# A change to a kernel

A Trainium2 kernel in raw Bass. Each change is traced through the code before it is run; then its result is given, and at the end why.

## The inputs

From the reference program:

~~~python
kernel_name = 'mk_hybrid_d1_jaxref_r4_a3fcd7'
~~~

The reference program's inputs, by name, type and shape:

~~~text
L0_attn_a_hidden_states: float32 [8, 512, 256]
L0_attn_a_Wq: float32 [256, 256]
L0_attn_a_bq: float32 [256]
L0_attn_a_Wk: float32 [256, 256]
L0_attn_a_bk: float32 [256]
L0_attn_a_Wv: float32 [256, 256]
L0_attn_a_bv: float32 [256]
L0_attn_a_Wo: float32 [256, 256]
L0_attn_a_bo: float32 [256]
L0_attn_b_conv_w: float32 [256, 1, 4]
L0_attn_b_conv_b: float32 [256]
L0_attn_b_x_proj_dt_w: float32 [64, 256]
L0_attn_b_dt_proj_w: float32 [256, 64]
L0_attn_b_dt_proj_b: float32 [256]
L0_attn_b_B_proj_w: float32 [16, 256]
L0_attn_b_C_proj_w: float32 [16, 256]
L0_attn_b_A_log: float32 [256, 16]
L0_attn_b_D_param: float32 [256]
L0_ffn_router_w: float32 [256, 8]
L0_ffn_w1: float32 [8, 256, 512]
L0_ffn_w3: float32 [8, 256, 512]
L0_ffn_w2: float32 [8, 512, 256]
~~~

## The kernel

This version passes the check below. Parts that the changes do not touch are left out, as marked.

~~~python
from contextlib import ExitStack
import concourse.bass as bass
from concourse import mybir
F32 = mybir.dt.float32
BF16 = mybir.dt.bfloat16
I32 = mybir.dt.int32
ALU = mybir.AluOpType
ACT = mybir.ActivationFunctionType
AX = mybir.AxisListType
P = 128
B, S, H = 8, 512, 256
NH, HD = 16, 16
T = B * S
NT = T // P
QT = S // P
HC = H // P
E, F = 8, 512
# ... lines 18 to 25 stand in the diff
MTILES = ROUTED // P + E - 1
MTILES += MTILES % 2
SPARE = MTILES - ROUTED // P
ROWS = E * CAP + SPARE * P
LB = 4
RB = 8
NS, RANK, TAPS = 16, 64, 4
BCR = 2 * NS
MASKED = -1e30
BIG = 3.0e38
LN_EXP = 'natural_log_exp_and_others'
MAGIC = 12582912.0
CF_ID, CF_TRI, CF_ONE = 0, P, 2 * P
CF_IOTA = 3 * P
CF_FRESH = CF_IOTA + QT * E
CF_REGION = CF_FRESH + QT * E
CF_PART = CF_REGION + E
CF_TB = CF_PART + 1
CF_N = CF_TB + MTILES * E
CB_ID, CB_MT, CB_MR, CB_SEL = 0, 128, 256, 384
CB_N = CB_SEL + BCR * P
def rows(v, n):
    return v.rearrange("(a n) -> a n", a=1).to_broadcast([P, n])
def build_attention(nc, sems, x, cf, cb, d, eps, way, rest, x_rest):
    ident = cf[:, CF_ID:CF_ID + P]
    ident_b = cb[:, CB_ID:CB_ID + P]
    mask_t = cb[:, CB_MT:CB_MT + P]
    mask_r = cb[:, CB_MR:CB_MR + P]
    KOFF = [0, 512, 896, 1152]
    PTW = 1280
    HG = 32
    with ExitStack() as ctx:
        def sb(name, shape, dt=F32):
            return ctx.enter_context(nc.sbuf_tensor(name, shape, dt))
        def ps(name, shape):
            return ctx.enter_context(nc.psum_tensor(name, shape, F32))
        used = []
        def sem(name):
            used.append(sems.enter_context(nc.semaphore(name)))
            return used[-1]
        wqkvo = sb("wqkvo", [P, 4, HC, H])
        qkbias = sb("qkbias", [P, 4])
        vbias = sb("vbias", [P, H])
        obias = sb("obias", [P, H])
        stats = sb("at_stats", [P, QT, 6])
        mv = sb("at_mv", [P, QT, 2])
        lnvar = sb("at_lnvar", [P, QT])
        rstd = sb("at_rstd", [P, QT])
        pause = sb("at_pause", [P, 1])
        xh = sb("at_xh", [P, QT, H])
        xT = sb("at_xT", [P, HC, S])
        qk32 = sb("qk32", [P, 4, S])
        parts = sb("parts", [P, SPLITS, 4, S], BF16)
        KS = [sb(f"KS{i}", [MROWS, NH, S], BF16) for i in range(2)]
        QS = [sb(f"QS{i}", [MROWS, NH, S], BF16) for i in range(2)]
        V = [sb(f"V{i}", [P, QT, NH, HG]) for i in range(2)]
        rowmax = sb("rowmax", [P, QT, NH])
        m32 = sb("m32", [NH, S])
        mparts = sb("mparts", [NH, SPLITS, S], BF16)
        probs = [sb(f"probs{i}", [P, PTW]) for i in range(4)]
        recip = sb("recip", [P, 2, QT, 4])
        oT = sb("oT", [P, S])
        attn = sb("attn", [P, QT, H])
        attnT = sb("attnT", [P, HC, S])
        scr = nc.dram_tensor("qk_parts", [2, SPLITS, 4, P, S], BF16).ap()
        sc = [ps(f"sc{i}", [P, 512]) for i in range(3)]
        mx = [ps(f"mx{i}", [P, 512]) for i in range(2)]
        O = ps("O", [P, 512])
        misc = [ps(f"misc{i}", [P, 512]) for i in range(2)]
        w_in = sem("w_in")
        ones_set = sem("ones_set")
        stat_done = sem("stat_done")
        var_ready = sem("var_ready")
        ln_done = sem("ln_done")
        rstd_ready = sem("rstd_ready")
        xh_ready = sem("xh_ready")
        xT_psum = sem("xT_psum")
        xT_ready = sem("xT_ready")
        qk_psum = sem("qk_psum")
        qk_evac = sem("qk_evac")
        qk_rest1 = sem("qk_rest1")
# ... lines 107 to 113 stand in the diff
        mx_read = sem("mx_read")
        mT_psum = sem("mT_psum")
        mT_evac = sem("mT_evac")
        m_rest1 = sem("m_rest1")
        m_part2 = sem("m_part2")
        m_part3 = sem("m_part3")
        m_stacked = sem("m_stacked")
        sc_psum = sem("sc_psum")
        exp_done = sem("exp_done")
        pv_done = sem("pv_done")
        oT_evac = sem("oT_evac")
        o_turned = sem("o_turned")
        recip_done = sem("recip_done")
        o_read = sem("o_read")
        aT_psum = sem("aT_psum")
        aT_evac = sem("aT_evac")
        wo_psum = sem("wo_psum")
        wo_sum = sem("wo_sum")
        wo_evac = sem("wo_evac")
        NW = 7
        way.begin(sems, ctx, [misc[1], misc[0]], misc[0], attnT)
        def schedule(eng, norm, project, values, maxima, attend):
            for b in range(2):
                norm(b)
                project(b, b)
                values(b, b)
            maxima(0, 0)
            attend(0, 0, True, True)
            with eng.Fori(0, (B - 4) // 2) as it:
                for par in range(2):
                    attend(2 * it + 1 + par, 1 - par, True, True)
            attend(B - 3, 1, True, True)
            attend(B - 2, 0, True, False)
            attend(B - 1, 1, False, False)
# ... lines 148 to 153 stand in the diff
            if slot < FIRST_SLOT:
                return range(0)
            a = (slot - FIRST_SLOT) * PER_SLOT
            return range(a, min(a + PER_SLOT, len(units)))
        block = ctx.enter_context(nc.Block())
        @block.sync
        def _(sp):
            for i, w in enumerate(("Wq", "Wk", "Wv", "Wo")):
                sp.dma_start(wqkvo[:, i], d[w].rearrange("(c p) n -> p c n", p=P)).then_inc(w_in, 16)
            sp.dma_start(qkbias[:, :], d["bqk"]).then_inc(w_in, 16)
            sp.dma_start(vbias[:, :], rows(d["bv"], H)).then_inc(w_in, 16)
            sp.dma_start(obias[:, :], rows(d["bo"], H)).then_inc(w_in, 16)
# ... lines 166 to 187 stand in the diff
                    sp.dma_start(QS[par][KROWS + s:KROWS + s + 1], mparts[:, s, :]).then_inc(m_stacked, 16)
            def norm(b):
                pass
            def project(b, par):
                store_parts(b, par)
                stack(b, par)
            def values(b, par):
                pass
            def attend(b, par, nxt, more):
                if nxt:
                    maxima(b + 1, 1 - par)
                if more:
                    store_parts(b + 2, par)
                    stack(b + 2, par)
            schedule(sp, norm, project, values, maxima, attend)
        @block.gpsimd
        def _(pool):
            def norm(b):
                pass
            def project(b, par):
                pass
            def values(b, par):
                pass
            def maxima(b, par):
                pool.wait_ge(mT_evac, b + 1)
                nc.gpsimd.tensor_tensor(m32[:, :], m32[:, :], mparts[:, 0, :], ALU.subtract).then_inc(m_rest1, 1)
                pool.wait_ge(m_part2, b + 1)
                nc.gpsimd.tensor_tensor(mparts[:, 2, :], m32[:, :], mparts[:, 1, :], ALU.subtract).then_inc(m_part3, 1)
            def attend(b, par, nxt, more):
                if not isinstance(b, int) or b >= 1:
                    way.scatter(pool, b - 1, 1 - par)
                if nxt:
                    maxima(b + 1, 1 - par)
            way.start_pool(pool)
            schedule(pool, norm, project, values, maxima, attend)
            way.scatter(pool, B - 1, (B - 1) % 2)
        @block.scalar
        def _(act):
            def norm(b):
                act.wait_ge(var_ready, b + 1)
                nc.scalar.activation(lnvar[:, :], mv[:, :, 1], ACT.Ln, bias=eps[:, 0:1]).then_inc(ln_done, 1)
                act.wait_ge(ln_done, b + 1)
                nc.scalar.activation(rstd[:, :], lnvar[:, :], ACT.Exp, scale=-0.5).then_inc(rstd_ready, 1)
            def turned(b):
                for c in range(HC):
                    act.wait_ge(xT_psum, HC * b + c + 1)
                    nc.scalar.copy(xT[:, c, :], misc[1 - c][:, :]).then_inc(xT_ready, 1)
            def queries_keys(b, js):
                if not isinstance(b, int) or b >= 1:
                    act.wait_ge(qk_part3, b)
                    act.wait_ge(parts_out, 16 * b)
                for j in js:
                    act.wait_ge(qk_psum, 4 * b + j + 1)
                    nc.scalar.activation(parts[:, 0, j, :], misc[1 - j % 2][:, :], ACT.Identity, bias=qkbias[:, j:j + 1])
                    nc.scalar.activation(qk32[:, j, :], misc[1 - j % 2][:, :], ACT.Identity, bias=qkbias[:, j:j + 1]).then_inc(qk_evac, 1)
            def project(b, par):
                turned(b)
                queries_keys(b, range(4))
            def values(b, par):
                pass
            def first_part(b):
                act.wait_ge(mT_psum, b + 1)
                if not isinstance(b, int) or b >= 1:
                    act.wait_ge(m_stacked, 16 * SPLITS * b)
                nc.scalar.mul(mparts[:, 0, :], misc[0][0:NH, :], -1.0)
                nc.scalar.mul(m32[:, :], misc[0][0:NH, :], -1.0).then_inc(mT_evac, 1)
            def second_part(b):
                act.wait_ge(m_rest1, b + 1)
                nc.scalar.copy(mparts[:, 1, :], m32[:, :]).then_inc(m_part2, 1)
            def maxima(b, par):
                first_part(b)
                second_part(b)
            def group_out(b, g):
                act.wait_ge(pv_done, NH * b + 4 * g + 4)
                if g or not isinstance(b, int) or b >= 1:
                    act.wait_ge(o_turned, NH // 4 * b + g)
                nc.scalar.copy(oT[:, :], O[:, :]).then_inc(oT_evac, 1)
            def attend(b, par, nxt, more):
                for h in range(NH):
                    if h >= 4 or not isinstance(b, int) or b >= 1:
                        act.wait_ge(pv_done, NH * b + h - 3)
                    for n, (c0, c1) in enumerate(((0, 512), (512, 896), (896, 1280))):
                        act.wait_ge(sc_psum, 3 * (NH * b + h) + n + 1)
                        nc.scalar.activation(probs[h % 4][:, c0:c1], sc[n][:, 0:c1 - c0], ACT.Exp,
                                             scale=HD ** -0.5).then_inc(exp_done, 1)
# ... lines 273 to 287 left out
                    if nxt and h == MAXIMA_SLOT:
                        first_part(b + 1)
                    if nxt and h == MAXIMA_SLOT + 1:
                        second_part(b + 1)
                group_out(b, NH // 4 - 1)
# ... lines 293 to 301 left out
        def _(dve):
# ... lines 303 to 321 left out
            def values(b, par):
                if not isinstance(b, int) or b >= 2:
                    dve.wait_ge(pv_done, NH * (b - 1))
                for n in range(2):
                    dve.wait_ge(v_psum, 2 * b + n + 1)
                    nc.vector.tensor_tensor(
                        V[par][:, 2 * n:2 * n + 2, :, 0:HD],
                        misc[1 - n][:, :].rearrange("p (i h e) -> p i h e", i=2, h=NH),
                        vbias[:, :].rearrange("p (a h e) -> p a h e", a=1, h=NH).to_broadcast([P, 2, NH, HD]),
                        ALU.add).then_inc(v_evac, 1)
            def unit(b, u):
                h, n, i = units[u]
                dve.wait_ge(mx_psum, len(units) * b + u + 1)
                nc.vector.tensor_reduce(rowmax[:, i, h:h + n], mx[u % 2][:, 0:n * (i + 1) * P].rearrange("p (h k) -> p h k", h=n),
                                        AX.X, ALU.max).then_inc(mx_read, 1)
            def split(b, step):
# ... lines 338 to 349 left out
            def project(b, par):
                for step in range(3):
                    split(b, step)
            def maxima(b, par):
                for u in range(len(units)):
                    unit(b, u)
            def group(b, g):
                o = misc[g % 2][:, :].rearrange("p (i h e) -> p i h e", i=QT, h=4)
                dve.wait_ge(o_turned, NH // 4 * b + g + 1)
                if g == 0 and (not isinstance(b, int) or b >= 1):
                    dve.wait_ge(aT_psum, HC * b)
                nc.vector.reciprocal(recip[:, g % 2], o[:, :, :, HD]).then_inc(recip_done, 1)
                dve.wait_ge(recip_done, NH // 4 * b + g + 1)
                a = attn[:, :, 64 * g:64 * g + 64].rearrange("p i (h e) -> p i h e", h=4)
                nc.vector.tensor_tensor(a, o[:, :, :, 0:HD],
                                        recip[:, g % 2].rearrange("p i (h a) -> p i h a", a=1).to_broadcast([P, QT, 4, HD]),
                                        ALU.mult).then_inc(o_read, 1)
            def attend(b, par, nxt, more):
                for h in range(NH):
                    if nxt:
# ... lines 370 to 375 left out
                    if more and h in SPLIT_SLOTS:
                        split(b + 2, SPLIT_SLOTS.index(h))
# ... lines 378 to 388 left out
                group(b, NH // 4 - 1)
                for n in range(2):
# ... lines 391 to 395 left out
                    nc.vector.tensor_tensor(
                        xb, xb, obias[:, :].rearrange("p (a e) -> p a e", a=1).to_broadcast([P, 2, H]),
                        ALU.add).then_inc(wo_sum, 1)
                if more:
                    values(b + 2, par)
            for i in range(2):
                nc.vector.memset(KS[i][KROWS:MROWS], 1.0).then_inc(ones_set, 1)
                nc.vector.memset(V[i][:, :, :, HD:HG], 0.0).then_inc(ones_set, 1)
                dve.wait_ge(ones_set, 3 * i + 2)
                nc.vector.memset(V[i][:, :, :, HD:HD + 1], 1.0).then_inc(ones_set, 1)
            dve.wait_ge(w_in, 16 * NW)
            way.start_dve(dve)
            schedule(dve, norm, project, values, maxima, attend)
            dve.wait_ge(wo_sum, 2 * B)
            way.stats(dve, B - 1)
            way.normalize(dve, B - 1, (B - 1) % 2)
            way.choose(dve, B - 1)
            way.place(dve, B - 1, (B - 1) % 2)
        @block.tensor
        def _(pe):
            def turn_tokens(b):
                pe.wait_ge(xh_ready, b + 1)
                if isinstance(b, int) and b < 2:
                    if b:
                        pe.wait_ge(v_evac, 2 * b)
                else:
                    pe.wait_ge(o_read, NH // 4 * (b - 2) + 2)
                for c in range(HC):
                    for i in range(QT):
                        last = nc.tensor.transpose(misc[1 - c][:, i * P:(i + 1) * P], xh[:, i, c * P:(c + 1) * P], ident)
                    last.then_inc(xT_psum, 1)
            def queries_keys(b, js):
                for j in js:
                    if j < 2:
                        pe.wait_ge(xT_ready, HC * b + 2)
                    else:
                        pe.wait_ge(qk_evac, 4 * b + j - 1)
                    for c in range(HC):
                        last = nc.tensor.matmul(misc[1 - j % 2][:, :], wqkvo[:, j // 2, c, (j % 2) * P:(j % 2 + 1) * P],
                                                xT[:, c, :], start=c == 0, stop=c == HC - 1)
                    last.then_inc(qk_psum, 1)
            def norm(b):
                pass
            def project(b, par):
                turn_tokens(b)
                queries_keys(b, range(4))
            def values(b, par):
                for n in range(2):
                    if isinstance(b, int) and b < 2:
                        pe.wait_ge(qk_evac, 4 * b + n + 3)
                    else:
                        pe.wait_ge(wo_evac, 2 * (b - 2) + n + 1)
                    for i in range(2):
                        for c in range(HC):
                            t = 2 * n + i
                            last = nc.tensor.matmul(misc[1 - n][:, i * H:(i + 1) * H], xT[:, c, t * P:(t + 1) * P],
                                                    wqkvo[:, 2, c, :], start=c == 0, stop=c == HC - 1)
                    last.then_inc(v_psum, 1)
            def unit(b, par, u):
                h0, n, i = units[u]
                if u >= 2 or not isinstance(b, int) or b >= 1:
                    pe.wait_ge(mx_read, len(units) * b + u - 1)
                w = (i + 1) * P
                for j in range(n):
                    nc.tensor.matmul(mx[u % 2][:, j * w:(j + 1) * w], QS[par][0:KROWS, h0 + j, i * P:w], KS[par][0:KROWS, h0 + j, 0:w],
                                     start=True, stop=False)
                    last = nc.tensor.matmul(mx[u % 2][:, j * w + i * P:(j + 1) * w], ident_b, mask_r, start=False, stop=True)
                last.then_inc(mx_psum, 1)
            def turn_maxima(b):
                pe.wait_ge(mx_read, len(units) * (b + 1))
                if isinstance(b, int) and b == 0:
                    pe.wait_ge(v_evac, 4)
                else:
                    pe.wait_ge(o_read, NH // 4 * b - 1)
                for i in range(QT):
# ... lines 471 to 478 stand in the diff
                for n, kts in enumerate(((0,), (1,), (2, 3))):
                    if n:
                        ahead(2)
                    if h >= 1 or not isinstance(b, int) or b >= 1:
                        pe.wait_ge(exp_done, 3 * (NH * b + h - 1) + n + 1)
                    at = 0
                    for kt in kts:
                        w = S - kt * P
                        nc.tensor.matmul(sc[n][:, at:at + w], KS[par][:, h, kt * P:(kt + 1) * P], QS[par][:, h, kt * P:S],
                                         start=True, stop=False)
                        last = nc.tensor.matmul(sc[n][:, at:at + P], ident_b, mask_t, start=False, stop=True)
                        at += w
                    last.then_inc(sc_psum, 1)
            def weigh(b, par, h0):
                pe.wait_ge(exp_done, 3 * (NH * b + h0 + 2))
                if h0 % 4 == 0 and (h0 or not isinstance(b, int) or b >= 1):
                    pe.wait_ge(oT_evac, NH // 4 * b + h0 // 4)
                for kt in range(QT):
                    for h in (h0, h0 + 1):
                        r = slice(HG * (h % 4), HG * (h % 4) + HG)
                        last = nc.tensor.matmul(O[r, kt * P:S], V[par][:, kt, h, :],
                                                probs[h % 4][:, KOFF[kt]:KOFF[kt] + S - kt * P],
                                                start=kt == 0, stop=kt == QT - 1, skip_group_check=True)
                last.then_inc(pv_done, 2)
            def turn_heads(b, g, more):
                pe.wait_ge(oT_evac, NH // 4 * b + g + 1)
                if g == 0:
                    if isinstance(b, int) and b == 0:
                        pe.wait_ge(v_evac, 4)
                    else:
                        pe.wait_ge(way.placed, b)
                elif g >= 2:
                    pe.wait_ge(o_read, NH // 4 * b + g - 1)
                    if more:
                        pe.wait_ge(qk_evac, 4 * (b + 2) + 4)
                for i in range(QT):
                    last = nc.tensor.transpose(misc[g % 2][:, i * P:(i + 1) * P], oT[:, i * P:(i + 1) * P], ident)
                last.then_inc(o_turned, 1)
# ... lines 517 to 527 stand in the diff
                    ahead(2)
                    if h and h % 2 == 0:
                        weigh(b, par, h - 2)
                    ahead(8)
                    if more and h == XT_SLOT:
                        turn_tokens(b + 2)
                    if more and h == Q_SLOT:
                        queries_keys(b + 2, range(2))
                    if more and h == K_SLOT:
                        queries_keys(b + 2, range(2, 4))
                    if not isinstance(b, int) or b >= 1:
                        if h == 1:
                            if nxt:
                                pe.wait_ge(v_evac, 2 * (b + 2))
                            else:
                                pe.wait_ge(wo_evac, 2 * b)
                            way.turn(pe, b - 1, 1 - par)
                        if h == 2:
                            way.logits(pe, b - 1)
                        if h == 4:
                            way.count(pe, b - 1)
                    if h % 4 == 1 and h > 1:
                        turn_heads(b, h // 4 - 1, more)
                    if nxt and h == MAXIMA_SLOT:
                        turn_maxima(b + 1)
                weigh(b, par, NH - 2)
                turn_heads(b, NH // 4 - 1, more)
                pe.wait_ge(o_read, NH // 4 * (b + 1))
                if nxt:
                    pe.wait_ge(mT_evac, b + 2)
                for c in range(HC):
                    for i in range(QT):
                        last = nc.tensor.transpose(misc[1 - c][:, i * P:(i + 1) * P], attn[:, i, c * P:(c + 1) * P], ident)
                    last.then_inc(aT_psum, 1)
                pe.wait_ge(aT_evac, HC * (b + 1))
                for n in range(2):
                    for i in range(2):
                        for c in range(HC):
                            t = 2 * n + i
                            last = nc.tensor.matmul(misc[1 - n][:, i * H:(i + 1) * H], attnT[:, c, t * P:(t + 1) * P],
                                                    wqkvo[:, 3, c, :], start=c == 0, stop=c == HC - 1)
                    last.then_inc(wo_psum, 1)
                if more:
                    values(b + 2, par)
            pe.wait_ge(w_in, 16 * NW)
            pe.wait_ge(ones_set, 6)
            pe.wait_ge(way.router_in, 16)
            schedule(pe, norm, project, values, maxima, attend)
            pe.wait_ge(wo_evac, 2 * B)
            way.turn(pe, B - 1, (B - 1) % 2)
            way.logits(pe, B - 1)
            way.count(pe, B - 1)
    return used + way.used
def normalize_on_act(nc, act, to, x, b, mv, rstd, minus, shift, step, count):
    nc.scalar.activation(minus[:, :], rstd[:, :], ACT.Identity, scale=-1.0).then_inc(step, 1)
    act.wait_ge(step, 2 * count + 1)
    for i in range(QT):
        last = nc.scalar.activation(shift[:, i:i + 1], mv[:, i, 0:1], ACT.Identity, scale=minus[:, i:i + 1])
    last.then_inc(step, 1)
    act.wait_ge(step, 2 * count + 2)
    for i in range(QT):
        last = nc.scalar.activation(to[:, i, :], x[:, QT * b + i, :], ACT.Identity, scale=rstd[:, i:i + 1],
                                    bias=shift[:, i:i + 1])
    return last
class Router:
    CHOOSE, PLACE = 12, 9
    def __init__(self, nc, keep_sems, keep, tag, x, cf, eps, zero, xs, scattered):
        def sb(name, shape, dt=F32):
            return keep.enter_context(nc.sbuf_tensor(f"{tag}_{name}", shape, dt))
        self.tag, self.zero, self.scattered = tag, zero, scattered
        self.router = sb("router", [P, HC, E])
        self.slots = [sb(f"slots{c}", [P, NT], I32) for c in range(2)]
        self.weights = [sb(f"weights{c}", [P, NT]) for c in range(2)]
        self.tile_expert = sb("tile_expert", [P, MTILES], I32)
# ... lines 602 to 605 left out
        self.router_in, self.step_end, self.pads_ready, self.pads_in, self.gap_ready, self.ratio_ready = (
            keep_sems.enter_context(nc.semaphore(f"{tag}_{name}"))
# ... lines 608 to 615 left out
        self.part = cf[:, CF_PART:CF_PART + 1]
        self.tiles = cf[:, CF_TB:CF_TB + MTILES * E].rearrange("p (t e) -> p t e", e=E)
    def begin(self, sems, ctx, turn_banks, logit_bank, xT=None):
        nc = self.nc
        def sb(name, shape, dt=F32):
            return ctx.enter_context(nc.sbuf_tensor(f"{self.tag}_{name}", shape, dt))
        def sem(name):
            self.used.append(sems.enter_context(nc.semaphore(f"{self.tag}_{name}")))
            return self.used[-1]
        self.used = []
# ... lines 626 to 633 left out
        self.xh = [sb(f"xh{i}", [P, QT, H]) for i in range(2)]
        self.xT = sb("xT", [P, HC, S]) if xT is None else xT
# ... lines 636 to 662 left out
    def end(self, ctx):
        nc = self.nc
        def sb(name, shape, dt=F32):
            return ctx.enter_context(nc.sbuf_tensor(f"{self.tag}_{name}", shape, dt))
# ... lines 667 to 701 left out
    def choose(self, dve, r):
# ... lines 703 to 708 left out
        def over_e(a):
            return a.rearrange("p (t a) -> p t a", a=1).to_broadcast([P, QT, E])
# ... lines 711 to 725 left out
    def place(self, dve, r, par):
# ... lines 727 to 737 left out
        then(nc.vector.tensor_tensor(self.run[:, :, :], self.run[:, :, :],
                                     self.free[:, :].rearrange("p (e a) -> p e a", a=1).to_broadcast([P, E, QT]), ALU.add))
# ... lines 740 to 752 left out
    def finish_dve(self, dve):
# ... lines 754 to 760 left out
        then(nc.vector.tensor_tensor(self.padf[:, :], self.free[:, :], self.part.to_broadcast([P, E]), ALU.add))
# ... lines 762 to 767 left out
        then(nc.vector.tensor_tensor(self.tcmp[:, :, :], self.tiles,
                                     self.ends[:, :].rearrange("p (a e) -> p a e", a=1).to_broadcast([P, MTILES, E]), ALU.is_ge))
# ... lines 770 to 773 left out
        then(nc.vector.tensor_tensor(self.cmp[:, :, :, :], self.slotr[:, :, :].rearrange("p c (t a) -> p c t a", a=1).to_broadcast(shape),
                                     self.region[:, 1:E].rearrange("p (a b e) -> p a b e", a=1, b=1).to_broadcast(shape), ALU.is_ge))
        then(nc.vector.tensor_tensor(self.cmp[:, :, :, :], self.cmp[:, :, :, :],
                                     self.delta[:, 0:E - 1].rearrange("p (a b e) -> p a b e", a=1, b=1).to_broadcast(shape), ALU.mult))
# ... lines 778 to 782 left out
        then(nc.vector.tensor_tensor(self.tcmp[:, :, :], self.tcmp[:, :, :],
                                     self.delta[:, :].rearrange("p (a e) -> p a e", a=1).to_broadcast([P, MTILES, E]), ALU.mult))
# ... lines 785 to 827 left out
    def _tick(self, n):
        return self.nc.gpsimd.tensor_tensor(self.tick[:, n:n + 1], self.part, self.part, ALU.mult)
# ... lines 830 to 849 left out
def build_experts(nc, sems, tag, cf, weights, weights_in, w_in, xs, ys, tile_expert, tile_row, stored):
    ident = cf[:, CF_ID:CF_ID + P]
    w1, w3, w2 = weights
    with ExitStack() as ctx:
        def sb(name, shape, dt=F32):
            return ctx.enter_context(nc.sbuf_tensor(f"{tag}_{name}", shape, dt))
        def ps(name, shape):
            return ctx.enter_context(nc.psum_tensor(f"{tag}_{name}", shape, F32))
        def sem(name):
            return sems.enter_context(nc.semaphore(f"{tag}_{name}"))
        xin = sb("xin", [P, LB, H])
# ... lines 861 to 864 left out
        yo = sb("yo", [P, LB, H])
# ... lines 866 to 887 left out
        def _(sp):
            for e in range(1, E):
                sp.wait_ge(w_in, 48 * e)
                for w, w_dram in zip(weights, weights_in):
                    sp.dma_start(w[:, e], w_dram[e].rearrange("(c p) f -> p c f", p=P)).then_inc(w_in, 16)
        @block.gpsimd
        def _(pool):
# ... lines 895 to 909 left out
        def _(act):
# ... lines 911 to 928 left out
        def _(dve):
            def put_out(it, t, par, n):
                dve.wait_ge(out_done, t + 1)
                nc.vector.tensor_copy(yo[:, n, :], out_p[par][:, 0:H]).then_inc(y_ready, 1)
# ... lines 933 to 955 left out
        def _(pe):
# ... lines 957 to 985 left out
            def down(t, par):
# ... lines 987 to 990 left out
                for c in range(FC):
                    last = nc.tensor.matmul(out_p[par][:, 0:H], hT[par][:, c, :], w2[:, e, c, :], start=c == 0, stop=c == FC - 1)
# ... lines 993 to 1013 left out
class Gather:
    def __init__(self, nc, sems, ctx, tag, x, ys, way, fetched):
        self.nc, self.x, self.ys, self.way, self.fetched = nc, x, ys, way, fetched
        self.got = ctx.enter_context(nc.sbuf_tensor(f"{tag}_got", [P, RB, 2, H], F32))
        self.first = sems.enter_context(nc.semaphore(f"{tag}_first"))
# ... lines 1019 to 1030 left out
    def add(self, dve, tiles):
        for t in tiles:
            dve.wait_ge(self.fetched[t % RB], 32 * (t // RB + 1))
            self.nc.vector.scalar_tensor_tensor(out=self.x[:, t, :], in0=self.got[:, t % RB, 0, :],
                                                scalar=self.way.weights[0][:, t:t + 1], in1=self.x[:, t, :],
                                                op0=ALU.mult, op1=ALU.add).then_inc(self.first, 1)
        for t in tiles:
            dve.wait_ge(self.first, t + 1)
# ... lines 1039 to 1041 left out
def build_combine(nc, sems, tag, x, ys, way, fetched, out):
    with ExitStack() as ctx:
        gather = Gather(nc, sems, ctx, tag, x, ys, way, fetched)
        written = sems.enter_context(nc.semaphore(f"{tag}_written"))
        block = ctx.enter_context(nc.Block())
        @block.gpsimd
        def _(pool):
            gather.fetch(pool, range(NT))
        @block.vector
        def _(dve):
# ... lines 1052 to 1054 left out
        def _(sp):
            for t in range(0, NT, 2):
                sp.wait_ge(gather.added, t + 2)
                sp.dma_start(out[:, t:t + 2, :], x[:, t:t + 2, :]).then_inc(written, 16)
            sp.wait_ge(written, 16 * (NT // 2))
def build_mamba(nc, sems, x, cf, cb_in, d, eps, ys, way1, fetched, way2):
    ident = cf[:, CF_ID:CF_ID + P]
    AHEAD = 4
    ones = cf[:, CF_ONE:CF_ONE + 1].rearrange("p (a t) -> p a t", a=1).to_broadcast([P, HC, S])
    with ExitStack() as ctx:
        def sb(name, shape, dt=F32):
            return ctx.enter_context(nc.sbuf_tensor(f"ma_{name}", shape, dt))
        def ps(name, shape):
            return ctx.enter_context(nc.psum_tensor(f"ma_{name}", shape, F32))
        def sem(name):
            return sems.enter_context(nc.semaphore(f"ma_{name}"))
# ... lines 1071 to 1073 left out
        wdt2 = sb("wdt2", [RANK, H])
# ... lines 1075 to 1087 left out
        xh = sb("xh", [P, QT, H])
        xp = sb("xp", [P, HC, TAPS - 1 + S])
        xc = [sb(f"xc{i}", [P, HC, S]) for i in range(2)]
        low = sb("low", [RANK, S])
        mag = sb("mag", [P, HC, S])
        ez = sb("ez", [P, HC, S])
        up = sb("up", [P, HC, S])
        pos = sb("pos", [P, HC, S])
        dt = [sb(f"dt{i}", [P, HC, S]) for i in range(2)]
        dtx = [sb(f"dtx{i}", [P, HC, S]) for i in range(2)]
        bc32 = sb("bc32", [SPLITS * BCR, S])
        bcs = [sb(f"bcs{i}", [SPLITS * BCR, S], BF16) for i in range(2)]
        dA = [sb(f"dA{i}", [P, HC, S]) for i in range(AHEAD)]
        dBx = [sb(f"dBx{i}", [P, HC, S]) for i in range(2)]
        hs = [sb(f"hs{i}", [P, HC, S]) for i in range(2)]
        hC = [sb(f"hC{i}", [P, HC, S]) for i in range(2)]
        yT = sb("yT", [P, HC, S])
# ... lines 1105 to 1164 left out
        def between(n, b, par, nxt, more, norm, prepare):
            if nxt and n in prepare:
# ... lines 1167 to 1171 left out
        def _(sp):
# ... lines 1173 to 1183 left out
        def _(pool):
# ... lines 1185 to 1198 left out
            def split(b, par):
# ... lines 1200 to 1202 left out
                r = slice(2 * BCR, 3 * BCR)
                nc.gpsimd.tensor_tensor(bcs[par][r], bc32[r], bcs[par][r], ALU.subtract).then_inc(bc_ready, 1)
                pool.wait_ge(bc_ready, b + 1)
            prepare = {0: split, 1: soft}
            def states(b, par, nxt, more):
                for n in range(2):
                    between(n, b, par, nxt, more, {}, prepare)
# ... lines 1210 to 1220 left out
        def _(act):
# ... lines 1222 to 1274 left out
            def states(b, par, nxt, more):
                act.wait_ge(dt_ready, b + 1)
                for n in range(NS):
# ... lines 1278 to 1283 left out
                    between(n, b, par, nxt, more, norm, prepare)
# ... lines 1285 to 1296 left out
        def _(dve):
# ... lines 1298 to 1323 left out
            def both(bank):
                return bank[:, :].rearrange("p (a t) -> p a t", a=1).to_broadcast([P, HC, S])
# ... lines 1326 to 1338 left out
            def read(b, par, n):
# ... lines 1340 to 1348 left out
            def states(b, par, nxt, more):
                for n in range(NS):
                    if n < NS - 1:
                        drive(b, par, n + 1)
                    read(b, par, n)
                    if n < NS - 1:
                        scan(b, par, n + 1)
                    between(n, b, par, nxt, more, norm, {})
# ... lines 1357 to 1370 left out
                if nxt:
# ... lines 1372 to 1379 left out
                if nxt:
# ... lines 1381 to 1392 left out
        def _(pe):
# ... lines 1394 to 1403 left out
            def conv(c):
                def step(b, par):
                    pe.wait_ge(xp_ready, HC * (b + 1))
                    for k in range(TAPS):
                        last = nc.tensor.matmul(pp[c][:, :], taps[:, c, k, :], xp[:, c, k:k + S], start=k == 0, stop=k == TAPS - 1)
# ... lines 1409 to 1446 left out
            def states(b, par, nxt, more):
                for n in range(NS):
                    if n < NS - 2:
                        spread_b(b, par, n + 2)
                    elif nxt:
# ... lines 1452 to 1454 left out
                    elif nxt:
                        spread_c(b + 1, 1 - par, 0)
                    between(n, b, par, nxt, more, {}, prepare)
                    add_up(b, par, n)
                    if not isinstance(b, int) or b >= 1:
                        if n == 12:
                            if nxt:
# ... lines 1462 to 1490 left out
def build_ffn(nc, sems, tag, cf, weights_in, xs, ys, way, stored):
    with ExitStack() as ctx:
        def sb(name, shape):
            return ctx.enter_context(nc.sbuf_tensor(f"{tag}_{name}", shape, F32))
        w1 = sb("w1", [P, E, HC, F])
        w3 = sb("w3", [P, E, HC, F])
        w2 = sb("w2", [P, E, FC, H])
        w_in = sems.enter_context(nc.semaphore(f"{tag}_w_in"))
        way.end(ctx)
        with nc.Block() as block:
            @block.vector
            def _(dve):
                way.finish_dve(dve)
            @block.scalar
            def _(act):
# ... lines 1506 to 1508 left out
            def _(sp):
                for w, w_dram in zip((w1, w3, w2), weights_in[1:]):
# ... lines 1511 to 1513 left out
def build_layers(nc, hidden, cf_in, cb_in, attention_in, mamba_in, ffn_in, out):
# ... lines 1515 to 1517 left out
    xs = nc.dram_tensor("expert_rows_in", [ROWS, H], F32).ap()
    ys = nc.dram_tensor("expert_rows_out", [MTILES * P, H], F32).ap()
    with ExitStack() as sems, ExitStack() as ctx:
        x = ctx.enter_context(nc.sbuf_tensor("x", [P, NT, H], F32))
        cf = ctx.enter_context(nc.sbuf_tensor("cf", [P, CF_N], F32))
        cb = ctx.enter_context(nc.sbuf_tensor("cb", [P, CB_SEL], BF16))
        eps = ctx.enter_context(nc.sbuf_tensor("eps", [P, 1], F32))
        zero = ctx.enter_context(nc.sbuf_tensor("zero", [P, 1, H], F32))
        x_rest = sems.enter_context(nc.semaphore("x_rest"))
        x_loaded = sems.enter_context(nc.semaphore("x_loaded"))
        zeroed = sems.enter_context(nc.semaphore("zeroed"))
        cleared = sems.enter_context(nc.semaphore("cleared"))
        pool_dmas = [(sems.enter_context(nc.semaphore(f"scattered_{tag}")),
                      [sems.enter_context(nc.semaphore(f"stored_{tag}_{i}")) for i in range(LB)],
                      [sems.enter_context(nc.semaphore(f"fetched_{tag}_{i}")) for i in range(RB)]) for tag in ("f1", "f2")]
        with nc.Block() as block:
            @block.sync
            def _(sp):
                sp.dma_start(cf[:, :], cf_in).then_inc(x_loaded, 16)
                sp.dma_start(x[:, 0:QT, :], x_in[:, 0:QT, :]).then_inc(x_loaded, 16)
                sp.dma_start(cb[:, 0:CB_SEL], cb_in[:, 0:CB_SEL]).then_inc(x_loaded, 16)
                sp.wait_ge(zeroed, 1)
                sp.dma_start(xs[E * CAP:ROWS].rearrange(token_major, p=P),
                             zero[:, :, :].to_broadcast([P, SPARE, H])).then_inc(cleared, 16)
                sp.wait_ge(x_loaded, 48)
            @block.vector
            def _(dve):
                nc.vector.memset(eps[:, :], EPS)
                nc.vector.memset(zero[:, :, :], 0.0).then_inc(zeroed, 1)
        def router(keep, tag, pool_dmas):
            return Router(nc, sems, keep, tag, x, cf, eps, zero, xs, pool_dmas[0])
        with ExitStack() as keep1, ExitStack() as keep2:
            way1 = router(keep1, "f1", pool_dmas[0])
            way2 = router(keep2, "f2", pool_dmas[1])
            with nc.Block() as block:
                @block.sync
                def _(sp):
                    for way in (way1, way2):
                        sp.dma_start(way.router[:, :, :], ffn_in[0].rearrange("(c p) e -> p c e", p=P)).then_inc(way.router_in, 16)
                    sp.wait_ge(cleared, 16)
            with ExitStack() as attention_sems:
                rest = [(x[:, QT:2 * QT, :], x_in[:, QT:2 * QT, :]), (x[:, 2 * QT:, :], x_in[:, 2 * QT:, :])]
                used = build_attention(nc, attention_sems, x, cf, cb, attention_in, eps, way1, rest, x_rest)
                with nc.Block() as block:
                    @block.gpsimd
                    def _(pool):
                        for s in used:
                            pool.sem_clear(s)
            build_ffn(nc, sems, "f1", cf, ffn_in, xs, ys, way1, pool_dmas[0][1])
            build_mamba(nc, sems, x, cf, cb_in, mamba_in, eps, ys, way1, pool_dmas[0][2], way2)
            build_ffn(nc, sems, "f2", cf, ffn_in, xs, ys, way2, pool_dmas[1][1])
            build_combine(nc, sems, "f2", x, ys, way2, pool_dmas[1][2], x_out)
def _tables(np, bf16):
    i = np.arange(P)
    cf = np.zeros((P, CF_N), np.float32)
    cf[:, CF_ID:CF_ID + P] = np.eye(P)
    cf[:, CF_TRI:CF_TRI + P] = i[:, None] < i[None, :]
    cf[:, CF_ONE:CF_ONE + P] = 1
    cf[:, CF_IOTA:CF_IOTA + QT * E] = np.tile(np.arange(E) - E, QT)
    cf[:, CF_FRESH:CF_FRESH + QT * E] = np.tile(np.arange(QT) > 0, E)
    cf[:, CF_REGION:CF_REGION + E] = np.arange(E) * CAP
    cf[:, CF_PART] = i
    cf[:, CF_TB:CF_TB + MTILES * E] = np.repeat(np.arange(MTILES) * P, E)
    cb = np.zeros((P, CB_N), bf16)
    cb[:, CB_ID:CB_ID + P] = np.eye(P)
    cb[:, CB_MT:CB_MT + P] = np.where(i[:, None] > i[None, :], MASKED, 0)
    cb[:, CB_MR:CB_MR + P] = np.where(i[None, :] > i[:, None], MASKED, 0)
    for r in range(BCR):
        for s in range(SPLITS):
            cb[s * BCR + r, CB_SEL + r * P:CB_SEL + (r + 1) * P] = 1
    return cf, cb
def kernel(**inputs):
    import ml_dtypes as _ml
    import numpy as _np
    import concourse.bacc as _bacc
    from concourse import mybir as _mybir
    from concourse.bass_utils import run_bass_kernel_spmd as _run
    a = {k: _np.asarray(v) for k, v in inputs.items()}
    def by_half(v):
        return v.reshape(HC, P).T
    at = {k: a["L0_attn_a_" + k] for k in ("Wq", "bq", "Wk", "bk", "Wv", "bv", "Wo", "bo")}
# ... lines 1599 to 1606 stand in the diff
        "BC_proj_w": _np.concatenate([ma["B_proj_w"], ma["C_proj_w"]] * SPLITS, 0).T,
        "A_log": ma["A_log"], "D_param": by_half(ma["D_param"]),
    }
    ffn = {k: a["L0_ffn_" + k] for k in ("router_w", "w1", "w3", "w2")}
    nc = _bacc.Bacc("TRN2", target_bir_lowering=False, num_devices=1)
    arrays = {}
    def dram(name, v):
        v = _np.ascontiguousarray(v)
        arrays[f"in_{name}_dram"] = v
        return nc.dram_tensor(f"in_{name}_dram", v.shape, _mybir.dt.from_np(v.dtype), kind="ExternalInput").ap()
    hidden_in = dram("hidden", a["L0_attn_a_hidden_states"])
    cf_in, cb_in = dram("cf", cf), dram("cb", cb)
    attention_in = {k: dram(k, v) for k, v in attention.items()}
    mamba_in = {k: dram(k, v) for k, v in mamba.items()}
    ffn_in = [dram(k, v) for k, v in ffn.items()]
    out = nc.dram_tensor("out_0_dram", (B, S, H), _mybir.dt.from_np(_np.dtype("float32")), kind="ExternalOutput").ap()
    build_layers(nc, hidden_in, cf_in, cb_in, attention_in, mamba_in, ffn_in, out)
    r = _run(nc, [arrays], core_ids=[0])
    return r.results[0]["out_0_dram"]
~~~

## The check

Each version is built for the chip and then run in the instruction-level simulator with its race detector on. The run must end, and the outputs must be finite and agree with the reference within bounds. A version can fail by a data race, a semaphore race, a deadlock, NaN or inf, wrong values, a read of memory that it has not written, or a refusal by the build. The simulator fills memory that was never written with NaN and refuses most reads of bytes that still belong to an earlier tile.

## Change 1, to the kernel above

~~~diff
--- before.py
+++ after.py
@@ -18,8 +18,8 @@
 FC = F // P
 EPS = 1e-5
 SPLITS = 3
-PAIRS = ((0, 0), (0, 1), (1, 0), (1, 1), (0, 2), (2, 0))
-KROWS = len(PAIRS) * HD
+QRUNS, KRUNS = ((0, 3), (0, 2), (0, 1)), (0, 1, 2)
+KROWS = sum(n for _, n in QRUNS) * HD
 MROWS = KROWS + SPLITS
 ROUTED = 2 * T
 CAP = T + P
@@ -107,7 +107,7 @@
         qk_part2 = sem("qk_part2")
         qk_part3 = sem("qk_part3")
         parts_out = sem("parts_out")
-        stacked = sem("stacked")
+        stacked = [sem(f"stacked{m}") for m in range(2)]
         v_psum = sem("v_psum")
         v_evac = sem("v_evac")
         mx_psum = sem("mx_psum")
@@ -148,6 +148,7 @@
         SPLIT_SLOTS = (13, 14, 15)
         NORM_SLOT, XT_SLOT, Q_SLOT, K_SLOT = 5, 10, 11, 12
         units = [(h + j, n, i) for h in range(0, NH, 4) for i, n in enumerate((4, 2, 1, 1)) for j in range(0, 4, n)]
+        HALF_UNITS = (0, len(units) // 2)
         FIRST_SLOT, PER_SLOT = 5, 5
         MAXIMA_SLOT = 14
         def unit_range(slot):
@@ -166,22 +167,29 @@
             for to, source in rest:
                 sp.dma_start(to, source).then_inc(x_rest, 16)
             def store_parts(b, par):
-                split, read = b + 1, 16 * 12 * (b - 1)
+                split, read = b + 1, 16 * 2 * len(QRUNS) * (b - 1)
                 sp.compute_val(read)
                 sp.wait_ge(qk_part3, split)
                 if not isinstance(b, int) or b >= 2:
-                    sp.wait_ge(stacked, read)
+                    sp.wait_ge(stacked[0], read)
+                    sp.wait_ge(stacked[1], read)
                 sp.dma_start(scr[par].rearrange("s j p t -> p s j t"), parts[:, :, :, :]).then_inc(parts_out, 16)
             def stack(b, par):
-                written, used = 16 * (b + 1), NH * (b - 1)
-                sp.compute_val(used)
+                written = 16 * (b + 1)
+                sp.compute_val(written)
                 sp.wait_ge(parts_out, written)
-                if not isinstance(b, int) or b >= 2:
-                    sp.wait_ge(pv_done, used)
-                for n, (kp, qp) in enumerate(PAIRS):
-                    r = slice(HD * n, HD * n + HD)
-                    sp.dma_start(QS[par][r], scr[par, qp, 0:2].rearrange("m (g e) t -> e (m g) t", e=HD)).then_inc(stacked, 16)
-                    sp.dma_start(KS[par][r], scr[par, kp, 2:4].rearrange("m (g e) t -> e (m g) t", e=HD)).then_inc(stacked, 16)
+                for m in range(2):
+                    if not isinstance(b, int) or b >= 2:
+                        sp.wait_ge(sc_psum, 3 * (NH * (b - 2) + 8 * (m + 1)))
+                    heads = slice(8 * m, 8 * m + 8)
+                    r = 0
+                    for (first, n), part in zip(QRUNS, KRUNS):
+                        q = scr[par, first:first + n, m].rearrange("s (e g) t -> s e (g t)", e=HD)
+                        k = scr[par, part:part + 1, 2 + m].rearrange("s (e g) t -> s e (g t)", e=HD)
+                        sp.dma_start(QS[par][r:r + n * HD, heads].rearrange("(s e) g t -> s e (g t)", s=n), q).then_inc(stacked[m], 16)
+                        sp.dma_start(KS[par][r:r + n * HD, heads].rearrange("(s e) g t -> s e (g t)", s=n),
+                                     k.to_broadcast([n, HD, 8 * S])).then_inc(stacked[m], 16)
+                        r += n * HD
             def maxima(b, par):
                 sp.wait_ge(m_part3, b + 1)
                 for s in range(SPLITS):
@@ -471,8 +479,9 @@
                     last = nc.tensor.transpose(misc[0][0:NH, i * P:(i + 1) * P], rowmax[:, i, :], ident)
                 last.then_inc(mT_psum, 1)
             def maxima(b, par):
-                pe.wait_ge(stacked, 16 * 12 * (b + 1))
                 for u in range(len(units)):
+                    if u in HALF_UNITS:
+                        pe.wait_ge(stacked[HALF_UNITS.index(u)], 16 * 2 * len(QRUNS) * (b + 1))
                     unit(b, par, u)
                 turn_maxima(b)
             def scores(b, par, h, ahead):
@@ -517,11 +526,11 @@
             def attend(b, par, nxt, more):
                 pe.wait_ge(m_stacked, 16 * SPLITS * (b + 1))
                 for h in range(NH):
-                    if nxt and h == FIRST_SLOT:
-                        pe.wait_ge(stacked, 16 * 12 * (b + 2))
                     todo = list(unit_range(h)) if nxt else []
                     def ahead(n):
                         for u in todo[:n]:
+                            if u in HALF_UNITS:
+                                pe.wait_ge(stacked[HALF_UNITS.index(u)], 16 * 2 * len(QRUNS) * (b + 2))
                             unit(b + 1, 1 - par, u)
                         del todo[:n]
                     scores(b, par, h, ahead)
@@ -1599,8 +1608,9 @@
     ma = {k: a["L0_attn_b_" + k] for k in ("conv_w", "conv_b", "x_proj_dt_w", "dt_proj_w", "dt_proj_b",
                                            "B_proj_w", "C_proj_w", "A_log", "D_param")}
     cf, cb = _tables(_np, _ml.bfloat16)
-    attention = {k: at[k].T for k in ("Wq", "Wk", "Wv", "Wo")}
-    attention.update(bqk=_np.concatenate([at["bq"], at["bk"]]).reshape(2 * HC, P).T, bv=at["bv"], bo=at["bo"])
+    by_dim = _np.arange(H).reshape(HC, NH // HC, HD).transpose(0, 2, 1).reshape(H)
+    attention = {"Wq": at["Wq"].T[:, by_dim], "Wk": at["Wk"].T[:, by_dim], "Wv": at["Wv"].T, "Wo": at["Wo"].T}
+    attention.update(bqk=_np.concatenate([at["bq"][by_dim], at["bk"][by_dim]]).reshape(2 * HC, P).T, bv=at["bv"], bo=at["bo"])
     mamba = {
         "conv_w": ma["conv_w"][:, 0], "conv_b": by_half(ma["conv_b"]), "x_proj_dt_w": ma["x_proj_dt_w"].T,
         "dt_proj_w": ma["dt_proj_w"].T, "dt_proj_b": by_half(ma["dt_proj_b"]),
~~~

### Trace

1. The hunks in order:
 - Constants: `PAIRS` becomes `QRUNS`/`KRUNS`, and `KROWS` is recomputed.
 - `stacked` becomes two semaphores.
 - `HALF_UNITS` is new.
 - `store_parts` waits on both semaphores. `stack` waits on `sc_psum` instead of `pv_done`, and writes QS/KS in head halves with fewer, longer DMAs, K broadcast.
 - PE `maxima` waits per half. PE `attend` loses its slot-5 wait and waits inside `ahead`.
 - Host: the columns of Wq and Wk and their biases are permuted by `by_dim`.

2. Row pairing. The old (k,q) pairs were 00, 01, 10, 11, 02, 20. The new runs give k0 with q0, q1, q2, then k1 with q0, q1, then k2 with q0. That is the same set of six in another order. `KROWS` = (3+2+1)*16 = 96 and `MROWS` = 99, both as before. QS and KS rows are ordered alike, so the contraction is the same sum up to order. The memset of `KS[i][KROWS:MROWS]` still starts at partition 96.

3. Host permutation. `arange(256).reshape(2, 8, 16).transpose(0,2,1)` puts original feature 128m+16g+e at position 128m+8e+g. The projection for j writes part j, with m = j%2, and partition p = 8e+g. The view `(e g) t` with e=16 splits p as 8e+g. Head 8m+g, dim e therefore lands in row e of the run at head slot 8m+g. `bqk` takes the same index before `reshape(4, 128).T`, so column j matches. V and Wo are not permuted, and V's heads stay h*16+e. Does anything else read `qk32` or `parts` by head? `split` is left out, but the printed ACT lines treat partitions uniformly.

4. Shapes. `scr[par, first:first+n, m]` is [n,128,512] and becomes [n,16,4096]. Steps g=512 and t=1 merge. The destination `QS[par][r:r+48, 0:8]` is [48,8,512] and becomes [3,16,4096], contiguous within a row (8 of 16 heads, 8192 bytes). K is [1,16,4096], broadcast on the leading dimension to [n,16,4096]. A repeated source is allowed, and each destination element is named once. r runs 0, 48, 80 and ends at 96. All is bf16, so nothing casts on this queue. The longest run count is 48 per DMA, far below 65,535.

5. Does the destination break the partition rule? Its view has s stepping 16 partitions and e stepping one. The Trainium skill's DMA page warns that a non-leading dimension stepping whole partitions on the SBUF side builds and runs but mis-addresses on the chip. Here (s, e) is an in-order split: step 16 rows count n over step one row count 16, which is exactly one run of 16n partitions. Whether the lowering folds it back is not printed. As a flat pattern it names the intended bytes, so wrong values arise only if it stays unfolded and dimension 0 alone is honoured. This remains a residual risk.

6. Semaphore counts. Each `stack` gives each `stacked[m]` three runs times two DMAs times 16 = 96. PE waits for `16*2*3*(b+1)` = 96(b+1), and `store_parts` for 96(b-1). These agree.

7. Units. Per group of four heads: 1+2+4+4 = 11, so 44 in all. `HALF_UNITS` = (0, 22), and unit 22 is the first of group h=8. Units 0 to 21 touch heads 0-7 only, hence `stacked[0]`. Slots: slot 5 has units 0-4, slot 9 has 20-24, and slot 13 has 40-43. Both waits are met on the way, and `scores` of batch b+1 comes after both in PE order.

8. Overwrite of QS/KS. `stack(b)` with m=0 waits for `sc_psum` >= 3*(16(b-2)+8). For b=2 that is 24, heads 0-7 of batch 0; m=1 waits 48, all heads. For b=7: 264 and 288. The increment sits on the last matmul of each score group, and matmuls complete in program order, so every KS/QS read of those heads has ended. Do the maxima units of batch b-2 read the same buffer? They were issued in the attend before (or in `maxima(0)`), earlier on PE. `weigh` reads V and probs only, so dropping `pv_done` releases nothing else.

9. The maxima rows 96-98 of QS[par] are written for batch b+2 only after `m_part3`, which follows `turn_maxima(b+2)` in attend b+1. All scores of batch b precede that on PE.

10. scr reuse. `store_parts(2)` waits both at 96, then overwrites scr[0], read by stack 0. `stack` waits `parts_out` 16(b+1) before reading. For b=7 the wait is 576 = 96*6, stacks 0 to 5. Both halves are waited, so no read of scr[par] is left open.

11. Can a wait be met by the following stack's increments? `stack(b)` m=0 starts after head 7 of batch b-2. PE issued unit 0 in slot 5 after its wait at 96b, so stack b-1's half 0 had finished. For m=1, unit 22 in slot 9 waited likewise before head 15. In the prologue, stack 1 may be issued before stack 0 is confirmed, so in `maxima(0)` the 96 could be reached by mixed increments. DMA order on a queue is no completion order. The version before had this same shape: stacks 0 and 1 issued in sequence onto one `stacked`, first waited at 192. The split neither adds overlap between batches nor removes a wait there. That opening was accepted by the check, though it is not closed by a printed line.

12. Deadlock? In attend b, SP waits `m_part3` b+2 (slots 14-15 of PE and ACT), then `qk_part3`, then `sc_psum` up to head 15. None of these needs stack b+2. PE first needs stack b+2 in slot 5 of attend b+1. The last iterations: b=5 stacks batch 7, and b=6 has `more` false. No cycle forms.

13. Loop values. `b` is an expression in the Fori, and the products by constants are of the kind already waited on. `compute_val(written)` takes an int or expression as `used` did. The one extra semaphore joins `used` through `sem`, so it is cleared. The total in use is not printed, but growth is one.

14. Weighing. Values, counts and reuse orders hold. The riskiest new access is the earlier overwrite of KS/QS, closed by `sp.wait_ge(sc_psum, 3 * (NH * (b - 2) + 8 * (m + 1)))`. What remains is the split partition dimension of step 5 (wrong values or a refusal) and the prologue of step 11. The forecast is that the version passes.

Verdict before the run: it passes the check (chance of passing: 77 in 100).

### Result

The version was refused by the build.

~~~text
AssertionError: Cannot rearrange SBTensorHandle or PSumTensorHandle across different partitions
  line 210, in _: schedule(sp, norm, project, values, maxima, attend)
  line 138, in schedule: project(b, b)
  line 201, in project: stack(b, par)
  line 189, in stack: sp.dma_start(QS[par][r:r + n * HD, heads].rearrange("(s e) g t -> s e (g t)", s=n), q).then_inc(stacked[m], 16)
~~~

## Trying a fix

Step 5 found this as its residual risk: line 189's `"(s e) g t -> s e (g t)"` on `QS` is the SBUF rearrange "across different partitions". `KS` has the same slip. A repair must split runs into unreshaped 16-partition destinations; counts then follow six blocks.

~~~diff
--- before.py
+++ after.py
@@ -19,6 +19,6 @@
 EPS = 1e-5
 SPLITS = 3
-QRUNS, KRUNS = ((0, 3), (0, 2), (0, 1)), (0, 1, 2)
-KROWS = sum(n for _, n in QRUNS) * HD
+QRUNS, KRUNS = (0, 1, 2, 0, 1, 0), (0, 0, 0, 1, 1, 2)
+KROWS = len(QRUNS) * HD
 MROWS = KROWS + SPLITS
 ROUTED = 2 * T
@@ -184,11 +184,10 @@
                     heads = slice(8 * m, 8 * m + 8)
                     r = 0
-                    for (first, n), part in zip(QRUNS, KRUNS):
-                        q = scr[par, first:first + n, m].rearrange("s (e g) t -> s e (g t)", e=HD)
-                        k = scr[par, part:part + 1, 2 + m].rearrange("s (e g) t -> s e (g t)", e=HD)
-                        sp.dma_start(QS[par][r:r + n * HD, heads].rearrange("(s e) g t -> s e (g t)", s=n), q).then_inc(stacked[m], 16)
-                        sp.dma_start(KS[par][r:r + n * HD, heads].rearrange("(s e) g t -> s e (g t)", s=n),
-                                     k.to_broadcast([n, HD, 8 * S])).then_inc(stacked[m], 16)
-                        r += n * HD
+                    for qp, kp in zip(QRUNS, KRUNS):
+                        q = scr[par, qp, m].rearrange("(e g) t -> e g t", e=HD)
+                        k = scr[par, kp, 2 + m].rearrange("(e g) t -> e g t", e=HD)
+                        sp.dma_start(QS[par][r:r + HD, heads], q).then_inc(stacked[m], 16)
+                        sp.dma_start(KS[par][r:r + HD, heads], k).then_inc(stacked[m], 16)
+                        r += HD
             def maxima(b, par):
                 sp.wait_ge(m_part3, b + 1)
~~~

Both sides of each DMA are now [16, 8, 512], and no SBUF operand is rearranged, so this refusal goes. Each half takes twelve DMAs; every wait uses `len(QRUNS)`, hence 192 per stack. Long runs, head halves and early reuse remain, while the K broadcast is replaced by separate copies. The chief risk is a semaphore race between the opening stacks, which the build error could have hidden; the earlier version had the same opening, so passing is likely. Chance of passing: 83 in 100.

The patched version passed the check.

The pass confirms that whole 16-partition destinations cure the refusal for the check; no chip ran them. The broadcast K copies are given up, and a stack takes 24 DMAs where the change had 12; head halves and early reuse stay. The try's "must split runs" is false: the message bars splitting the partition dimension, not a destination of 48 partitions.

## Why change 1 failed

The builder's rule decides: in raw Bass, a `rearrange` on an SBUF or PSUM tensor (in the message, `SBTensorHandle or PSumTensorHandle`) must leave dimension 0, the partitions, whole. It stands beside the Trainium skill's rule that an operand's partitions come from dim 0 alone, but acts earlier, at the build. Before the change, `stack` sliced `QS[par][r]` and `KS[par][r]` directly and rearranged only the DRAM side.

On a chip. The build refuses this version, so no program exists and nothing reaches a chip.

The trace in hindsight. Step 5 found the right expression and let it go: "Whether the lowering folds it back is not printed". It asked where the bytes go, and left open whether a partition dimension may be split at all. Step 4 had already accepted the destination as [3,16,4096], and step 14 named "a refusal" but kept the pass.

The kernel before the change gave the hint: views such as `misc[1 - n][:, :].rearrange("p (i h e) -> p i h e", ...)` leave dimension 0 alone, while `"(c p) n -> p c n"` stands on a DRAM input.

Step 1's "fewer" DMAs is false: six pairs took 12 per stack, and three runs in two halves take 12 as well.

Step 11 left the opening unclosed, though for the patched version printed lines close it. Stack 1 waits for `parts_out` at 32, so for all of store 1. That store has 128 partitions and so uses all 16 engines. By the Trainium skill, each engine's semaphore write lands after all its earlier writes, those of stack 0 included. So in the patched version, where both sides of each DMA are [16, 8, 512], stack 0 is complete before stack 1 starts, and stack 1's increments come after those that the first waits on `stacked[m]` count. The patched version keeps the shared `stacked[m]` and passed. The counts in steps 6, 8 and 10 hold for change 1; the patched version has 192 in place of 96 per stack and half.

To carry over. When a change rearranges an SBUF or PSUM tensor, for a DMA's SBUF side or for a compute operand, check that `rearrange` leaves the partition dimension whole; right byte order does not make a split of that dimension acceptable to the builder.
